# A change to a kernel

A Trainium2 kernel in raw Bass. Each change is traced through the code before it is run; then its result is given, and at the end why.

## The inputs

From the reference program:

~~~python
kernel_name = 'mk_vit_tower_d1_tok_img256_r4_be659f'
~~~

The reference program's inputs, by name, type and shape:

~~~text
x: float32 [16, 64, 128, 64]
L0_tok_W: float32 [64, 1152]
L0_attn_Wk: float32 [64, 64]
L0_attn_Wq: float32 [64, 64]
L0_attn_Wv: float32 [64, 64]
L0_attn_Wlr: float32 [64, 1]
L0_attn_blr: float32 [1]
L0_attn_Ws: float32 [2, 64, 64]
L0_attn_bs: float32 [2, 64]
L0_ffn_gate_w: float32 [64, 16]
L0_ffn_gate_b: float32 [16]
L0_ffn_w1: float32 [16, 64, 128]
L0_ffn_w2: float32 [16, 64, 128]
L0_ffn_w3: float32 [16, 128, 64]
~~~

## The kernel

This version passes the check below. Parts that the changes do not touch are left out, as marked.

~~~python
import concourse.bass as bass
from concourse import mybir
from contextlib import ExitStack
F32 = mybir.dt.float32
F32R = mybir.dt.float32r
BF16 = mybir.dt.bfloat16
U32 = mybir.dt.uint32
ALU = mybir.AluOpType
ACT = mybir.ActivationFunctionType
AX = mybir.AxisListType
B, C, T, V = 16, 64, 128, 64
D = 64
# ... lines 13 to 15 left out
G = 2
PAIRS = B // G
CH = 512
BLK = CH // 128
NT = BLK * G
Q = 4
RP = STRIDE // Q
SLOTS = NPATCH // 2 + 1
NE, HID = 16, 128
PICKS = 2
# ... lines 26 to 28 left out
ROW = 2 * D + 2
REGION = NTOK + 128
PAD_ROW = NE * REGION
NTILES = NTOK * PICKS // 128 + NE
GT = 4
# ... lines 34 to 54 left out
    put("keys", np.tile(NE - np.arange(NE) * 1.0, (128, 1)))
# ... lines 56 to 63 left out
def vit_tower(nc, x, tok_W, Wk, Wq, Wv, Wlr, blr, Ws, bs, gate_w, gate_b, w1, w2, w3, consts, out, debug=None):
    xs = nc.dram_tensor("routed_rows", (PAD_ROW + 128, ROW), F32, kind="Internal").ap()
    ys = nc.dram_tensor("expert_rows", (NTOK * PICKS, D), F32, kind="Internal").ap()
    ctx = ExitStack()
    with ctx:
        def sb(name, shape, dt=F32, at=ctx):
            return at.enter_context(nc.sbuf_tensor(name, shape, dt))
        def sem(name):
            return ctx.enter_context(nc.semaphore(name))
        def ps(name, at, shape=(128, CH)):
            return at.enter_context(nc.psum_tensor(name, list(shape), F32))
# ... lines 75 to 82 left out
        H = sb("H", [128, PAIRS, 2, CH])
        X = sb("X", [128, PAIRS, 2, CH])
# ... lines 85 to 103 left out
def phase_a(nc, ctx, sb, sem, ps, const, env):
    x, tok_W, Wk, Wq, Wv, Wlr, blr, Ws, bs, consts = (env[n] for n in "x tok_W Wk Wq Wv Wlr blr Ws bs consts".split())
    cst, ident, wkq, bias, hbias, H, X, grads, zsum = (env[n] for n in "cst ident wkq bias hbias H X grads zsum".split())
# ... lines 107 to 109 left out
    with ExitStack() as a:
# ... lines 111 to 115 left out
        hT, xt, sq, keys, s0, q0, x1, s1, q1, dd, tha, Z1, Z0, x1T, Z1T, Z0T = (two(n) for n in (
            "hT xt sq keys s0 q0 x1 s1 q1 dd tha Z1 Z0 x1T Z1T Z0T".split()))
        msum = sb("msum", [128, 2, NT], at=a)
        vsum = sb("vsum", [128, 2, NT], at=a)
        std = sb("std", [128, 2, NT], at=a)
        rstd = sb("rstd", [128, 2, NT], at=a)
# ... lines 122 to 127 left out
        x_in = [sem("x_in0"), sem("x_in1")]
        s_tok = [sem("s_tok0"), sem("s_tok1")]
# ... lines 130 to 135 left out
        def load_half(q, it, half):
            for g in range(G):
                b = it * G + g
                n = SLOTS if half == 0 else SLOTS - 1
                for rp in range(RP):
                    q.dma_start(xb[rp * C:(rp + 1) * C, half, g, 0:n, :],
                                x_rows[bass.ds(b, 1), rp, :, half * 8:half * 8 + n, :]).then_inc(x_in[half], 16)
                    if half == 1:
                        q.dma_start(xb[rp * C:(rp + 1) * C, half, g, n, :].rearrange("p (q v) -> p q v", q=Q),
                                    x_last[bass.ds(b, 1), T - 1, :, :].rearrange("a c v -> c a v").to_broadcast([C, Q, V])
                                    ).then_inc(x_in[half], 16)
        per_half = [16 * G * RP, 32 * G * RP]
        with nc.Block() as block:
            @block.sync
            def _(sp):
                sp.dma_start(cst[:, :], consts[:, :]).then_inc(c_in, 16)
                for r in range(RP):
                    sp.dma_start(tw[:, :, r, :], tw_src).then_inc(wt_in, 16)
                load_half(sp, 0, 0)
                load_half(sp, 0, 1)
                with sp.Fori(0, PAIRS - 1, 1) as it:
                    for half in range(2):
                        sp.wait_ge(s_tok[half], it + 1)
# ... lines 159 to 169 stand in the diff
                        pool.wait_ge(s["Tx1"], old)
                        pool.wait_ge(s["d1"], old)
                        pool.tensor_tensor(x1[:, c, :], keys[:, c, :], s0[:, c, :], ALU.add).then_inc(s["x1"], 1)
                    for c in range(2):
                        pool.wait_ge(s["d1"], n[c])
                        pool.wait_ge(s["a1"], n[c])
# ... lines 176 to 181 stand in the diff
                    for k, w in ((WK, Wk), (WV, Wv), (WQ, Wq), (W0, Ws[0]), (W1, Ws[1])):
                        act.dma_start(wkq[r, k, r], w).then_inc(w_in, 16)
                    act.dma_start(wlr[r, :], Wlr).then_inc(w_in2, 16)
                    for l in range(2):
# ... lines 186 to 196 stand in the diff
                        act.wait_ge(s["Th"], n[c])
                        if c == 0:
                            act.wait_ge(m_done, 2)
                        act.activation(H[:, bass.ds(it, 1), c, :], Bk[c][0][:, :], ACT.Copy).then_inc(s["Hs"], 1)
                    for c in range(2):
                        act.wait_ge(s["xc"], n[c])
# ... lines 203 to 209 stand in the diff
                        act.activation(X[:, bass.ds(it, 1), c, :], Bk[c][1][:, :], ACT.Copy).then_inc(s["X"], 1)
                    for c in range(2):
                        act.wait_ge(s["K"], n[c])
                        act.wait_ge(s["z0"], old)
                        act.wait_ge(s["x1"], old)
                        act.activation(keys[:, c, :], Bk[c][0][:, :], ACT.Copy).then_inc(s["keys"], 1)
                    for c in range(2):
                        act.wait_ge(s["z0"], n[c])
                        act.wait_ge(s["q0"], old)
                        act.wait_ge(s["Z0"], old)
                        act.activation(s0[:, c, :], Bk[c][1][:, :], ACT.Silu, bias=bias[:, 0:1])
                        act.activation(q0[:, c, :], Bk[c][1][:, :], ACT.Tanh, bias=hbias[:, 0:1], scale=0.5).then_inc(s["a0"], 1)
                    for c in range(2):
                        act.wait_ge(s["z1"], n[c])
                        act.wait_ge(s["d"], old)
                        act.wait_ge(s["Z1"], old)
                        act.activation(s1[:, c, :], Bk[c][0][:, :], ACT.Silu, bias=bias[:, 1:2])
                        act.activation(q1[:, c, :], Bk[c][0][:, :], ACT.Tanh, bias=hbias[:, 1:2], scale=0.5).then_inc(s["a1"], 1)
                    for c in range(2):
                        act.wait_ge(s["A"], n[c])
                        act.wait_ge(s["D"], old)
                        act.activation(tha[:, c, :], Bk[c][0][:, :], ACT.Tanh, bias=hbias[:, 2:3], scale=0.5).then_inc(s["tha"], 1)
                    for name, src, dst, bank, used in (("x1T", "Tx1", x1T, 0, "g1"), ("Z1T", "TZ1", Z1T, 1, "g1"),
                                                       ("Z0T", "TZ0", Z0T, 0, "g0")):
                        for c in range(2):
                            act.wait_ge(s[src], n[c])
                            act.wait_ge(s[used], old)
# ... lines 237 to 242 stand in the diff
                    return t.rearrange("p (t f) -> p t f", f=D)
                for oh in range(2):
                    dve.wait_ge(m_ps, oh + 1)
                    for r in range(RP):
                        rows = slice(r * C, (r + 1) * C)
                        src = (S[oh][rows, :] if oh < 2 else None).rearrange("p (o hh r q) -> p hh r q o", hh=2, r=RP, q=Q)
# ... lines 249 to 254 left out
                    r = slice(g * D, (g + 1) * D)
                    dve.tensor_copy(wkq[r, WA, r], wlr[r, :].to_broadcast([D, D]))
                dve.tensor_scalar(hbias[:, :], bias[:, :], 0.5, None, ALU.mult).then_inc(w_set, 1)
                dve.wait_ge(t_ps, 1)
# ... lines 259 to 267 stand in the diff
                        dve.tensor_reduce(msum[:, c, :], h, AX.X, ALU.add).then_inc(s["msum"], 1)
                    for c in range(2):
                        h = tiles(H[:, bass.ds(it, 1), c, :].rearrange("p a n -> p (a n)"))
                        dve.wait_ge(s["msum"], n[c])
                        dve.wait_ge(s["g0"], old)
# ... lines 273 to 279 stand in the diff
                    dve.wait_ge(s["rstd"], one)
                    for c in range(2):
                        dve.tensor_tensor(tiles(xt[:, c, :]), tiles(xt[:, c, :]), bc(rstd[:, c, :]), ALU.mult).then_inc(s["xt"], 1)
                    def slopes(sl, th, ready, p, q):
                        for c in range(2):
                            dve.wait_ge(s[ready], n[c])
                            dve.scalar_tensor_tensor(th[:, c, :], sl[:, c, :], -1.0, th[:, c, :], ALU.add, ALU.mult).then_inc(s[p], 1)
                        for c in range(2):
                            dve.wait_ge(s[p], n[c])
                            dve.scalar_tensor_tensor(th[:, c, :], sl[:, c, :], 1.0, th[:, c, :], ALU.add, ALU.subtract).then_inc(s[q], 1)
                    slopes(s0, q0, "a0", "p0", "q0")
                    for c in range(2):
                        dve.wait_ge(s["V"], n[c])
                        dve.wait_ge(s["x1"], n[c])
                        dve.wait_ge(s["Z1"], old)
                        dve.tensor_tensor(dd[:, c, :], x1[:, c, :], Bk[c][1][:, :], ALU.subtract).then_inc(s["d1"], 1)
                    slopes(s1, q1, "a1", "p1", "q1")
                    for c in range(2):
                        dve.wait_ge(s["tha"], n[c])
                        dve.wait_ge(s["d"], n[c])
                        dve.scalar_tensor_tensor(dd[:, c, :], tha[:, c, :], 1.0, dd[:, c, :], ALU.add, ALU.mult).then_inc(s["D"], 1)
                    for c in range(2):
                        dve.wait_ge(s["D"], n[c])
                        dve.wait_ge(s["q1"], n[c])
                        dve.wait_ge(s["TZ1"], old)
                        dve.scalar_tensor_tensor(Z1[:, c, :], q1[:, c, :], 1.0, dd[:, c, :], ALU.mult, ALU.mult,
                                                 accum_out=zsum[:, 0, bass.ds(it * 2 + c, 1)]).then_inc(s["Z1"], 1)
                    for c in range(2):
                        dve.wait_ge(s["dx"], n[c])
                        dve.wait_ge(s["TZ0"], old)
                        dve.tensor_tensor(Z0[:, c, :], dd[:, c, :], Bk[c][1][:, :], ALU.add).then_inc(s["E"], 1)
                    for c in range(2):
                        dve.wait_ge(s["E"], n[c])
                        dve.scalar_tensor_tensor(Z0[:, c, :], q0[:, c, :], 1.0, Z0[:, c, :], ALU.mult, ALU.mult,
                                                 accum_out=zsum[:, 1, bass.ds(it * 2 + c, 1)]).then_inc(s["Z0"], 1)
                    dve.wait_ge(s["g0"], n[1])
                    dve.wait_ge(s["gacc"], one)
# ... lines 317 to 322 stand in the diff
                            for g in range(G):
                                last = pe.matmul(S[half][g * D:(g + 1) * D, :].rearrange("p (m v) -> p m v", v=V), M[:, hh, q, :],
                                                 xb[:, half, g, hh:hh + 8, q * V:(q + 1) * V],
                                                 start=(hh == 0 and q == 0), stop=(hh == 1 and q == Q - 1))
                            if hh == 1 and q == Q - 1:
                                last.then_inc(s_tok[half], 1)
# ... lines 329 to 339 left out
                for half in range(2):
                    pe.wait_ge(x_in[half], per_half[half])
                    for _ in stage1(half):
                        pass
                pe.wait_ge(w_set, 2)
                def transposes(c, bank, src):
                    for k in range(BLK):
# ... lines 347 to 354 stand in the diff
                        return X[:, bass.ds(it, 1), c, :].rearrange("p a n -> p (a n)")
                    def t_h(c):
                        pe.wait_ge(s["hT"], n[c])
                        pe.wait_ge(s["Z0T"], old)
                        transposes(c, 0, hT).then_inc(s["Th"], 1)
                    def t_x(c):
                        pe.wait_ge(s["xt"], n[c])
                        transposes(c, 1, xt).then_inc(s["Tx"], 1)
                    def k_(c):
                        pe.wait_ge(s["X"], n[c])
                        mm(c, 0, WK, xk(c)).then_inc(s["K"], 1)
                    def z_0(c):
                        pe.wait_ge(s["keys"], n[c])
                        mm(c, 1, W0, keys[:, c, :]).then_inc(s["z0"], 1)
                    def z_1(c):
                        pe.wait_ge(s["x1"], n[c])
                        mm(c, 0, W1, x1[:, c, :]).then_inc(s["z1"], 1)
                    def v_(c):
                        pe.wait_ge(s["a0"], n[c])
# ... lines 374 to 377 left out
                    def dx(c):
                        pe.wait_ge(s["Z1"], n[c])
                        mm(c, 1, W1T, Z1[:, c, :]).then_inc(s["dx"], 1)
                    def t_x1(c):
                        pe.wait_ge(s["tha"], n[c])
                        transposes(c, 0, x1).then_inc(s["Tx1"], 1)
                    def t_z1(c):
                        pe.wait_ge(s["E"], n[c])
                        transposes(c, 1, Z1).then_inc(s["TZ1"], 1)
                    def t_z0(c):
                        pe.wait_ge(s["Z0"], n[c])
                        pe.wait_ge(s["x1T"], n[c])
                        transposes(c, 0, Z0).then_inc(s["TZ0"], 1)
                    def grad(c, slot, lhs, rhs, name):
                        for k in range(BLK):
                            cols = slice(k * 128, (k + 1) * 128)
                            last = pe.matmul(GB[:, slot, :], lhs[:, c, cols], rhs[:, c, cols],
                                             start=(c == 0 and k == 0), stop=(c == 1 and k == BLK - 1))
                        last.then_inc(s[name], 1)
# ... lines 397 to 403 stand in the diff
                        grad(c, 1, xt, Z0T, "g0")
                    steps = [t_h, t_x, k_, z_0, z_1, v_, a_, dx, t_x1, t_z1, t_z0, g_1, g_0]
                    fill = iter(())
                    for i, step in enumerate(steps):
                        for c in range(2):
                            step(c)
                            if more and i == 0 and c == 1:
                                pe.wait_ge(x_in[0], (it + 2) * per_half[0])
                                fill = stage1(0)
                            if more and i == 6 and c == 0:
                                for _ in fill:
                                    pass
                                pe.wait_ge(x_in[1], (it + 2) * per_half[1])
# ... lines 417 to 423 left out
def phase_g(nc, ctx, sb, sem, ps, const, env):
    wkq, bias, grads, zsum, fold, nW, nb = (env[n] for n in "wkq bias grads zsum fold nW nb".split())
    WK, W0, W1 = 0, 3, 4
    with ExitStack() as a:
# ... lines 428 to 430 left out
        par = sb("par", [128, 2, D + 1], at=a)
# ... lines 432 to 478 left out
def phase_b(nc, ctx, sb, sem, ps, const, env):
    wkq, H, X, nW, nb, bias, ident, xs, w12h, w12l, w3s, carry = (env[n] for n in
        "wkq H X nW nb bias ident xs w12h w12l w3s carry".split())
    WQ = 6
    J = NT * PICKS
    with ExitStack() as a:
# ... lines 485 to 492 left out
        q, s0, x1, s1, r, xt, sq, x2 = (two(n) for n in "bq bs0 bx1 bs1 br bxt bsq bx2".split())
        rows = [sb(f"rows{c}", [128, PICKS, NT, ROW], at=a) for c in range(2)]
        msum, vsum, std, rstd, m1, m2, dm, th, km = (two(n, NT) for n in "bm bv bstd brstd bm1 bm2 bdm bth bkm".split())
        L, ge = (two(n, NT * NE) for n in "bL bge".split())
        OH, SC, SL = (two(n, NE * J) for n in "bOH bSC bSL".split())
        base = two("bbase", NE)
        slotf = two("bslotf", J)
        slot = sb("bslot", [128, 2, J], U32, at=a)
        ids = sb("bids", [128, 2 * J], at=a)
        Bk = [[ps(f"bchain{c}{i}", a) for i in range(2)] for c in range(2)]
        RK = [ps(f"brank{c}", a, (128, 2, NE)) for c in range(2)]
# ... lines 504 to 509 stand in the diff
            def _(sp):
                for g in range(G):
                    rs = slice(g * D, (g + 1) * D)
                    for k, w in ((0, env["w1"]), (1, env["w2"])):
                        sp.dma_start(w12[rs, :, k * HID:(k + 1) * HID], w.rearrange("e d h -> d e h")).then_inc(w_in, 16)
                sp.dma_start(gb[:, :], env["gate_b"].rearrange("(a n) -> a n", a=1).to_broadcast([128, NE])).then_inc(w_in2, 16)
                sp.wait_ge(z, 1)
# ... lines 517 to 532 stand in the diff
                                    out=xs, out_offset=bass.IndirectOffsetOnAxis(ap=slot[:, c, t * PICKS + k:t * PICKS + k + 1], axis=0),
                                    in_=rows[c][:, k, t, :], in_offset=None).then_inc(sent[c], 16)
                for c in range(2):
# ... lines 536 to 545 stand in the diff
                        act.activation(q[:, c, :], Bk[c][0][:, :], ACT.Copy).then_inc(s["q"], 1)
# ... lines 547 to 575 stand in the diff
                    return t.unsqueeze(1).to_broadcast([128, NT, NE])
                def tiles(t, f=D):
                    return t.rearrange("p (t f) -> p t f", f=f)
                dve.wait_ge(z, 3)
                dve.tensor_copy(tri[:, :], const("tri"))
                dve.tensor_copy(ids[:, :], const("ids"))
                dve.tensor_copy(carry[:, :], first).then_inc(v0, 1)
# ... lines 583 to 590 stand in the diff
                        ins.then_inc(s["v"], 1)
                    step.count = 0
                    def after(name, c):
                        dve.wait_ge(s["v"], done + AT[name][c])
                    for c in range(2):
# ... lines 596 to 602 stand in the diff
                    for c in range(2):
                        dve.wait_ge(s["s1"], n[c])
                        step("r", c, dve.tensor_tensor(r[:, c, :], x1[:, c, :], s1[:, c, :], ALU.add))
                    def Hc(c):
                        return H[:, bass.ds(it, 1), c, :].rearrange("p a n -> p (a n)")
                    for c in range(2):
                        dve.wait_ge(s["T"], n[c])
# ... lines 610 to 615 stand in the diff
                        step("xc", c, dve.scalar_tensor_tensor(tiles(xt[:, c, :]), bc(msum[:, c, :]), -1.0 / D, tiles(Hc(c)), ALU.mult, ALU.add))
# ... lines 617 to 623 stand in the diff
                        after("rstd", c)
# ... lines 625 to 631 stand in the diff
                        step("lo", c, dve.tensor_tensor(rows[c][:, 0, :, D:2 * D], tiles(xt[:, c, :]), rows[c][:, 0, :, 0:D], ALU.subtract))
                    for c in range(2):
                        dve.wait_ge(s["LG"], n[c])
                        step("L", c, dve.tensor_tensor(tiles(L[:, c, :], NE), tiles(Bk[c][1][:, 0:NT * NE], NE), per_e(gb[:, :]), ALU.add))
                    for pick, m in ((0, m1), (1, m2)):
                        p = f"p{pick}"
                        for c in range(2):
                            after("L" if pick == 0 else "L2", c)
                            step(p + "m", c, dve.tensor_reduce(m[:, c, :], tiles(L[:, c, :], NE), AX.X, ALU.max))
# ... lines 641 to 660 left out
                        step("dm", c, dve.tensor_tensor(dm[:, c, :], m1[:, c, :], m2[:, c, :], ALU.subtract))
# ... lines 662 to 693 left out
                    for c in range(2):
                        after("pick", c)
                        step("slotf", c, dve.tensor_reduce(slotf[:, c, :], SL[:, c, :].rearrange("p (e j) -> p j e", j=J), AX.X, ALU.add))
                    for c in range(2):
                        after("slotf", c)
                        step("slot", c, dve.tensor_copy(slot[:, c, :], slotf[:, c, :]))
                    for c in range(2):
                        after("slot", c)
                        dve.tensor_scalar(ids[:, c * J:(c + 1) * J], ids[:, c * J:(c + 1) * J], float(PICKS * G * TOK), None,
                                          ALU.add).then_inc(s["slot"], 1)
                    dve.wait_ge(s["slot"], n[1])
# ... lines 705 to 717 stand in the diff
                                  start=True, stop=True).then_inc(s["Q"], 1)
                    for c in range(2):
                        pe.wait_ge(s["q"], n[c])
                        pe.wait_ge(s["v"], done)
                        pe.matmul(Bk[c][1][:, :], nW[:, 0, :], q[:, c, :], start=True, stop=True).then_inc(s["z0"], 1)
                    for c in range(2):
                        pe.wait_ge(s["v"], done + AT["x1"][c])
                        pe.matmul(Bk[c][0][:, :], nW[:, 1, :], x1[:, c, :], start=True, stop=True).then_inc(s["z1"], 1)
                    for name, bank, src, ready in (("T", 1, r, "r"), ("Tx", 0, xt, "x2")):
                        for c in range(2):
                            pe.wait_ge(s["v"], done + AT[ready][c])
# ... lines 729 to 731 left out
                    for c in range(2):
                        pe.wait_ge(s["x2T"], n[c])
# ... lines 734 to 741 left out
_STEPS = ("x1 wlo r h2 msum xc vsum rstd x2 hi lo L p0m p0ge p0key p0km p0oh L2 p1m p1ge p1key p1km p1oh dm scan cnt "
          "wt1 wt2 id").split()
AT = {name: (2 * i + 1, 2 * i + 2) for i, name in enumerate(_STEPS)}
_N = 2 * len(_STEPS)
AT["base"], AT["carry"] = (_N + 1, _N + 3), (_N + 2, _N + 4)
for _i, _name in enumerate(("sl", "pick", "slotf", "slot")):
    AT[_name] = (_N + 5 + 2 * _i, _N + 6 + 2 * _i)
K = _N + 12
def phase_c(nc, ctx, sb, sem, ps, const, env):
    ident, xs, ys, w12h, w12l, w3s, carry = (env[n] for n in "ident xs ys w12h w12l w3s carry".split())
    GROUPS = NTILES // (2 * GT)
    with ExitStack() as a:
        pad = sb("pad", [128, ROW], at=a)
        xt = [sb(f"cx{c}", [128, GT, ROW], at=a) for c in range(2)]
        tag = [sb(f"ctag{c}", [128, GT, 2], at=a) for c in range(2)]
        xT = sb("cxT", [128, 2, GT * 128], F32R, at=a)
        gl, hid, hT = (sb(n, [128, 2, GT * HID], at=a) for n in ("cgl", "chid", "chT"))
# ... lines 759 to 765 left out
        table = sb("table", [1, 2, NTILES], U32, at=a)
        padrow = sb("padrow", [1, NE], U32, at=a)
        E_, XR = 0, 1
        TP = [ps(f"ct{c}", a, (128, GT * 128)) for c in range(2)]
        HP = [ps(f"ch{c}", a, (128, GT, 2 * HID)) for c in range(2)]
        YP = [ps(f"cyp{c}", a, (128, GT, 128)) for c in range(2)]
# ... lines 772 to 777 stand in the diff
            def _(sp):
                sp.wait_ge(z, 2)
                sp.wait_ge(v, 2)
                sp.dma_start(xs[PAD_ROW:PAD_ROW + 128, :], pad[:, :]).then_inc(pads, 16)
                for e in range(NE):
                    row = sp.value_load(padrow[0:1, e:e + 1], min_val=0, max_val=PAD_ROW - 128)
# ... lines 784 to 803 stand in the diff
                                in_=y[c][:, t, :], in_offset=None, bounds_check=NTOK * PICKS - 1, oob_is_err=False).then_inc(y_out[c], 16)
                for c in range(2):
# ... lines 806 to 814 stand in the diff
                        act.activation(xT[:, c, :], TP[c][:, :], ACT.Copy).then_inc(s["xT"], 1)
                    for c in range(2):
                        act.wait_ge(s["H"], n[c])
                        act.wait_ge(s["hid"], old)
                        act.activation(gl[:, c, :].rearrange("p (t h) -> p t h", h=HID), HP[c][:, :, 0:HID], ACT.Silu).then_inc(s["gl"], 1)
                    for c in range(2):
                        act.wait_ge(s["T2"], n[c])
                        act.wait_ge(s["Y"], old)
# ... lines 823 to 828 stand in the diff
                dve.tensor_tensor(nd[:, :], nf[0:NE, :], ident[0:NE, 0:NE], ALU.mult).then_inc(v, 1)
                dve.wait_ge(v, 3)
                dve.tensor_reduce(ncol[:, :], nd[:, :], AX.X, ALU.add).then_inc(v, 1)
# ... lines 832 to 844 left out
                dve.wait_ge(p_, 2)
                dve.tensor_scalar(table[:, E_, :], TP[0][0:1, 0:NTILES], float(NE - 1), None, ALU.min)
                dve.scalar_tensor_tensor(xf[:, :], const("tile", 1), 128.0, TP[1][0:1, 0:NTILES], ALU.mult, ALU.add).then_inc(ef_done, 1)
# ... lines 848 to 858 stand in the diff
                        dve.wait_ge(s["T2"], old)
                        g = gl[:, c, :].rearrange("p (t h) -> p t h", h=HID)
                        dve.tensor_tensor(hid[:, c, :].rearrange("p (t h) -> p t h", h=HID), g, HP[c][:, :, HID:], ALU.mult).then_inc(s["hid"], 1)
                    for c in range(2):
                        dve.wait_ge(s["Y"], n[c])
                        dve.wait_ge(s["tag"], n[c])
                        dve.tensor_tensor(y[c][:, :, :], YP[c][:, :, 0:D], tag[c][:, :, 0:1].to_broadcast([128, GT, D]),
# ... lines 866 to 871 stand in the diff
                pe.matmul(TP[0][0:1, 0:NTILES], both[:, 0:1], GE[:, :], start=True, stop=True)
# ... lines 873 to 880 stand in the diff
                        for t in range(GT):
                            last = pe.transpose(TP[c][:, t * 128:(t + 1) * 128], xt[c][:, t, 0:2 * D], ident)
                        last.then_inc(s["T1"], 1)
                    es = []
                    for c in range(2):
                        pe.wait_ge(s["xT"], n[c])
                        pe.wait_ge(s["hid"], old)
                        es.append([])
                        for t in range(GT):
                            e = pe.value_load(table[0:1, E_, bass.ds(it * (2 * GT) + (c * GT + t), 1)], min_val=0, max_val=NE - 1)
# ... lines 891 to 894 left out
                        last.then_inc(s["H"], 1)
                    for c in range(2):
                        pe.wait_ge(s["hid"], n[c])
# ... lines 898 to 900 left out
                    for c in range(2):
                        pe.wait_ge(s["hT"], n[c])
                        pe.wait_ge(s["y"], old)
# ... lines 904 to 906 left out
                        last.then_inc(s["Y"], 1)
def phase_d(nc, ctx, sb, sem, ps, const, env):
    H, ys, out = env["H"], env["ys"], env["out"]
    y_v = ys.rearrange("(b v c k n2 p) f -> b c n2 v k (p f)", v=V, c=2, k=BLK, n2=2, p=PICKS)
    o_v = out.rearrange("b (v c k n2) f -> b c n2 v k f", v=V, c=2, k=BLK, n2=2)
    with ExitStack() as a:
        slots = [(par, c) for par in range(2) for c in range(2)]
        yb = {k: sb(f"yb{k[0]}{k[1]}", [128, G, BLK, PICKS, D], at=a) for k in slots}
        o = {k: sb(f"o{k[0]}{k[1]}", [128, BLK, G, D], at=a) for k in slots}
        y_in = {k: sem(f"d_in{k[0]}{k[1]}") for k in slots}
        o_out = {k: sem(f"d_out{k[0]}{k[1]}") for k in slots}
        part, summed = sem("d_part"), sem("d_sum")
        with nc.Block() as block:
            @block.sync
# ... lines 921 to 927 stand in the diff
                                sp.dma_start(yb[par, c][n2 * V:(n2 + 1) * V, g].rearrange("v k p f -> v k (p f)"),
# ... lines 929 to 951 stand in the diff
_INS = ["x", "L0_tok_W", "L0_attn_Wk", "L0_attn_Wq", "L0_attn_Wv", "L0_attn_Wlr", "L0_attn_blr", "L0_attn_Ws", "L0_attn_bs",
        "L0_ffn_gate_w", "L0_ffn_gate_b", "L0_ffn_w1", "L0_ffn_w2", "L0_ffn_w3"]
def kernel(**inputs):
# ... lines 955 to 969 left out
~~~

## The check

Each version is built for the chip and then run in the instruction-level simulator with its race detector on. The run must end, and the outputs must be finite and agree with the reference within bounds. A version can fail by a data race, a semaphore race, a deadlock, NaN or inf, wrong values, a read of memory that it has not written, or a refusal by the build. The simulator fills memory that was never written with NaN and refuses most reads of bytes that still belong to an earlier tile. The race detector takes semaphore waits and drains, with what follows from them, as order. Queue order serves between TensorE's matmuls and transposes, except in the row-tile case below; on another engine it does not order a compute instruction's write after an earlier compute instruction's read, whatever the distance. It also counts as data races, when nothing orders them, two engines on one PSUM bank and 32-partition quadrant, reads included; two matmuls from different row tiles of one tiling mode into one bank and quadrant; and two Pool instructions in which different Q7 cores both read or both write the same 16 partitions, the cores being counted from each operand's start partition. A wait on an engine's compute instruction covers its earlier compute instructions. Most reads of SBUF or PSUM bytes last written under another tensor's name are refused, padding included.

## Change 1, to the kernel above

~~~diff
--- before.py
+++ after.py
@@ -159,11 +159,13 @@
                         load_half(sp, it + 1, half)
             @block.gpsimd
             def _(pool):
+                for name in "x1 d".split():
+                    pool.sem_inc(s[name], 1)
                 pool.memset(wkq[:, :, :], 0.0).then_inc(zeroed, 1)
                 pool.memset(bias[:, 3:4], EPS_LN).then_inc(zeroed, 1)
                 with pool.Fori(0, PAIRS, 1) as it:
-                    n = [pool.snap(it * 2 + 1), pool.snap(it * 2 + 2)]
-                    old = pool.snap(it * 2)
+                    n = [pool.snap(it * 2 + 2), pool.snap(it * 2 + 3)]
+                    old = pool.snap(it * 2 + 1)
                     for c in range(2):
                         pool.wait_ge(s["keys"], n[c])
                         pool.wait_ge(s["a0"], n[c])
@@ -176,6 +178,8 @@
                         pool.tensor_tensor(dd[:, c, :], dd[:, c, :], s1[:, c, :], ALU.add).then_inc(s["d"], 1)
             @block.scalar
             def _(act):
+                for name in "hT Hs sq std X keys a0 a1 tha x1T Z1T Z0T".split():
+                    act.sem_inc(s[name], 1)
                 act.wait_ge(zeroed, 2)
                 for g in range(G):
                     r = slice(g * D, (g + 1) * D)
@@ -186,11 +190,11 @@
                         act.dma_start(bias[r, l:l + 1], bs[l, :].rearrange("(d a) -> d a", a=1)).then_inc(w_in2, 16)
                 act.dma_start(bias[:, 2:3], blr.rearrange("(a n) -> a n", a=1).to_broadcast([128, 1])).then_inc(w_in2, 16)
                 with act.Fori(0, PAIRS, 1) as it:
-                    n = [act.snap(it * 2 + 1), act.snap(it * 2 + 2)]
-                    one = act.snap(it + 1)
-                    old = act.snap(it * 2)
-                    for c in range(2):
-                        act.wait_ge(s_tok[c], one)
+                    n = [act.snap(it * 2 + 2), act.snap(it * 2 + 3)]
+                    one = act.snap(it + 2)
+                    old = act.snap(it * 2 + 1)
+                    for c in range(2):
+                        act.wait_ge(s_tok[c], it + 1)
                         act.wait_ge(s["Th"], old)
                         act.activation(hT[:, c, :], S[c][:, :], ACT.Copy).then_inc(s["hT"], 1)
                     for c in range(2):
@@ -203,7 +207,7 @@
                         act.wait_ge(s["vs"], old)
                         act.activation(sq[:, c, :], xt[:, c, :], ACT.Square).then_inc(s["sq"], 1)
                     act.wait_ge(s["vs"], n[1])
-                    act.wait_ge(s["rstd"], it)
+                    act.wait_ge(s["rstd"], it + 1)
                     act.activation(std[:, :, :], vsum[:, :, :], ACT.Sqrt, bias=bias[:, 3:4], scale=1.0 / D).then_inc(s["std"], 1)
                     for c in range(2):
                         act.wait_ge(s["Tx"], n[c])
@@ -237,6 +241,8 @@
                             act.activation(dst[:, c, :], Bk[c][bank][:, :], ACT.Copy).then_inc(s[name], 1)
             @block.vector
             def _(dve):
+                for name in "msum xc vs rstd xt p0 q0 d1 p1 q1 D Z1 E Z0 gacc".split():
+                    dve.sem_inc(s[name], 1)
                 def bc(t):
                     return t.unsqueeze(2).to_broadcast([128, NT, D])
                 def tiles(t):
@@ -259,9 +265,9 @@
                 dve.tensor_scalar(wkq[:, W1T, :], MB[:, 0:128], 0.5, None, ALU.mult).then_inc(w_set, 1)
                 dve.memset(grads[:, :, :], 0.0).then_inc(s["gacc"], 1)
                 with dve.Fori(0, PAIRS, 1) as it:
-                    n = [dve.snap(it * 2 + 1), dve.snap(it * 2 + 2)]
-                    old = dve.snap(it * 2)
-                    one = dve.snap(it + 1)
+                    n = [dve.snap(it * 2 + 2), dve.snap(it * 2 + 3)]
+                    old = dve.snap(it * 2 + 1)
+                    one = dve.snap(it + 2)
                     for c in range(2):
                         h = tiles(H[:, bass.ds(it, 1), c, :].rearrange("p a n -> p (a n)"))
                         dve.wait_ge(s["Hs"], n[c])
@@ -273,7 +279,7 @@
                         dve.scalar_tensor_tensor(tiles(xt[:, c, :]), bc(msum[:, c, :]), -1.0 / D, h, ALU.mult, ALU.add).then_inc(s["xc"], 1)
                     for c in range(2):
                         dve.wait_ge(s["sq"], n[c])
-                        dve.wait_ge(s["std"], it)
+                        dve.wait_ge(s["std"], it + 1)
                         dve.tensor_reduce(vsum[:, c, :], tiles(sq[:, c, :]), AX.X, ALU.add).then_inc(s["vs"], 1)
                     dve.wait_ge(s["std"], one)
                     dve.reciprocal(rstd[:, :, :], std[:, :, :]).then_inc(s["rstd"], 1)
@@ -317,6 +323,8 @@
                     dve.tensor_tensor(grads[:, :, :], grads[:, :, :], GB[:, :, :], ALU.add).then_inc(s["gacc"], 1)
             @block.tensor
             def _(pe):
+                for name in "Th Tx K z0 z1 V A dx Tx1 TZ1 TZ0 g1 g0".split():
+                    pe.sem_inc(s[name], 1)
                 def stage1(half):
                     for hh in range(2):
                         for q in range(Q):
@@ -347,8 +355,8 @@
                         last = pe.transpose(Bk[c][bank][:, k * 128:(k + 1) * 128], src[:, c, k * 128:(k + 1) * 128], ident)
                     return last
                 def body(it, more):
-                    n = [pe.snap(it * 2 + 1), pe.snap(it * 2 + 2)] if more else [it * 2 + 1, it * 2 + 2]
-                    old = pe.snap(it * 2) if more else it * 2
+                    n = [pe.snap(it * 2 + 2), pe.snap(it * 2 + 3)] if more else [it * 2 + 2, it * 2 + 3]
+                    old = pe.snap(it * 2 + 1) if more else it * 2 + 1
                     def mm(c, bank, w, mov):
                         return pe.matmul(Bk[c][bank][:, :], wkq[:, w, :], mov, start=True, stop=True)
                     def xk(c):
@@ -397,7 +405,7 @@
                     def g_1(c):
                         pe.wait_ge(s["x1T"], n[c])
                         pe.wait_ge(s["Z1T"], n[c])
-                        pe.wait_ge(s["gacc"], pe.snap(it + 1) if more else it + 1)
+                        pe.wait_ge(s["gacc"], pe.snap(it + 2) if more else it + 2)
                         grad(c, 0, x1T, Z1T, "g1")
                     def g_0(c):
                         pe.wait_ge(s["Z0T"], n[c])
@@ -504,6 +512,7 @@
         w_in, w_in2, z, z2, v0 = sem("bw_in"), sem("bw_in2"), sem("b_zero"), sem("b_gate_in"), sem("b_set")
         s = {n: sem("b_" + n) for n in ("Q q z0 s0 z1 s1 T h2 sq std hi x2 Tx x2T LG th cnt RK slot half2 w_hi w_lo v".split())}
         sent = [sem("b_sent0"), sem("b_sent1")]
+        free = [sem("b_free0"), sem("b_free1")]
         keys, mask, first = const("keys"), const("mask"), const("first")
         with nc.Block() as block:
             @block.sync
@@ -517,16 +526,23 @@
                 for g in range(G):
                     sp.dma_start(wg[g * D:(g + 1) * D, g * NE:(g + 1) * NE], env["gate_w"]).then_inc(z2, 16)
                 sp.dma_start(w3s[:, 0:NE * D].rearrange("h (e o) -> h e o", o=D), env["w3"].rearrange("e h o -> h e o")).then_inc(w_in2, 16)
+                for c in range(2):
+                    sp.sem_inc(free[c], 1)
+                with sp.Fori(0, PAIRS, 1) as it:
+                    for c in range(2):
+                        sp.wait_ge(sent[c], (it + 1) * (16 * J))
+                        sp.sem_inc(free[c], 1)
             @block.gpsimd
             def _(pool):
                 pool.memset(wg[:, :], 0.0).then_inc(z, 1)
                 pool.memset(w3s[:, NE * D:], 0.0).then_inc(z, 1)
                 pool.memset(ones[:, :], 1.0).then_inc(z, 1)
                 with pool.Fori(0, PAIRS, 1) as it:
-                    n = [pool.snap(it * 2 + 1), pool.snap(it * 2 + 2)]
+                    n = [pool.snap(it * 2 + 2), pool.snap(it * 2 + 3)]
                     for c in range(2):
                         pool.wait_ge(s["slot"], n[c])
                         pool.wait_ge(s["half2"], n[c])
+                        pool.wait_ge(z, 3)
                         for t in range(NT):
                             for k in range(PICKS):
                                 pool.indirect_dma_start(
@@ -536,10 +552,12 @@
                     pool.wait_ge(sent[c], 16 * J * PAIRS)
             @block.scalar
             def _(act):
+                for name in "q s0 s1 sq std x2T half2 th w_hi".split():
+                    act.sem_inc(s[name], 1)
                 act.wait_ge(w_in, 16 * 2 * G)
                 with act.Fori(0, PAIRS, 1) as it:
-                    n = [act.snap(it * 2 + 1), act.snap(it * 2 + 2)]
-                    old = act.snap(it * 2)
+                    n = [act.snap(it * 2 + 2), act.snap(it * 2 + 3)]
+                    old = act.snap(it * 2 + 1)
                     for c in range(2):
                         act.wait_ge(s["Q"], n[c])
                         act.wait_ge(s["s0"], old)
@@ -547,29 +565,31 @@
                     act.activation(w12h[:, bass.ds(it * 2, 2), :], w12[:, bass.ds(it * 2, 2), :], ACT.Copy).then_inc(s["w_hi"], 1)
                     for c in range(2):
                         act.wait_ge(s["z0"], n[c])
-                        act.wait_ge(s["v"], it * K)
+                        act.wait_ge(s["v"], it * K + 1)
                         act.activation(s0[:, c, :], Bk[c][1][:, :], ACT.Silu, bias=nb[:, 0:1]).then_inc(s["s0"], 1)
                     for c in range(2):
                         act.wait_ge(s["z1"], n[c])
                         act.activation(s1[:, c, :], Bk[c][0][:, :], ACT.Silu, bias=nb[:, 1:2]).then_inc(s["s1"], 1)
                     for c in range(2):
-                        act.wait_ge(s["v"], it * K + AT["xc"][c])
+                        act.wait_ge(s["v"], it * K + 1 + AT["xc"][c])
                         act.activation(sq[:, c, :], xt[:, c, :], ACT.Square).then_inc(s["sq"], 1)
-                    act.wait_ge(s["v"], it * K + AT["vsum"][1])
+                    act.wait_ge(s["v"], it * K + 1 + AT["vsum"][1])
                     act.activation(std[:, :, :], vsum[:, :, :], ACT.Sqrt, bias=bias[:, 3:4], scale=1.0 / D).then_inc(s["std"], 1)
                     for c in range(2):
                         act.wait_ge(s["Tx"], n[c])
                         act.wait_ge(s["LG"], old)
                         act.activation(x2[:, c, :], Bk[c][0][:, :], ACT.Copy).then_inc(s["x2T"], 1)
                     for c in range(2):
-                        act.wait_ge(s["v"], it * K + AT["lo"][c])
-                        act.wait_ge(sent[c], it * 16 * J)
+                        act.wait_ge(s["v"], it * K + 1 + AT["lo"][c])
+                        act.wait_ge(free[c], it + 1)
                         act.activation(rows[c][:, 1, :, 0:2 * D], rows[c][:, 0, :, 0:2 * D], ACT.Copy).then_inc(s["half2"], 1)
                     for c in range(2):
-                        act.wait_ge(s["v"], it * K + AT["dm"][c])
+                        act.wait_ge(s["v"], it * K + 1 + AT["dm"][c])
                         act.activation(th[:, c, :], dm[:, c, :], ACT.Tanh, scale=0.5).then_inc(s["th"], 1)
             @block.vector
             def _(dve):
+                for name in "v slot".split():
+                    dve.sem_inc(s[name], 1)
                 def bc(t, n=D):
                     return t.unsqueeze(2).to_broadcast([128, NT, n])
                 def per_e(t):
@@ -583,8 +603,8 @@
                 dve.wait_ge(v0, 1)
                 dve.wait_ge(w_in2, 32)
                 with dve.Fori(0, PAIRS, 1) as it:
-                    n = [dve.snap(it * 2 + 1), dve.snap(it * 2 + 2)]
-                    done = dve.snap(it * K)
+                    n = [dve.snap(it * 2 + 2), dve.snap(it * 2 + 3)]
+                    done = dve.snap(it * K + 1)
                     def step(name, c, ins):
                         assert AT[name][c] == step.count + 1, (name, c, step.count)
                         step.count += 1
@@ -596,7 +616,7 @@
                         dve.wait_ge(s["q"], n[c])
                         dve.wait_ge(s["s0"], n[c])
                         step("x1", c, dve.tensor_tensor(x1[:, c, :], q[:, c, :], s0[:, c, :], ALU.add))
-                    dve.wait_ge(s["w_hi"], it + 1)
+                    dve.wait_ge(s["w_hi"], it + 2)
                     for c in range(2):
                         e = bass.ds(it * 2 + c, 1)
                         step("wlo", c, dve.tensor_tensor(w12l[:, e, :], w12[:, e, :], w12h[:, e, :].bitcast(F32), ALU.subtract))
@@ -610,6 +630,7 @@
                         step("h2", c, dve.tensor_tensor(Hc(c), Hc(c), Bk[c][1][:, :], ALU.add))
                     for c in range(2):
                         after("h2", c)
+                        dve.wait_ge(v0, 1)
                         step("msum", c, dve.tensor_reduce(msum[:, c, :], tiles(Hc(c)), AX.X, ALU.add))
                     for c in range(2):
                         after("msum", c)
@@ -617,7 +638,7 @@
                     for c in range(2):
                         dve.wait_ge(s["sq"], n[c])
                         step("vsum", c, dve.tensor_reduce(vsum[:, c, :], tiles(sq[:, c, :]), AX.X, ALU.add))
-                    dve.wait_ge(s["std"], it + 1)
+                    dve.wait_ge(s["std"], it + 2)
                     for c in range(2):
                         step("rstd", c, dve.reciprocal(rstd[:, c, :], std[:, c, :]))
                     for c in range(2):
@@ -625,7 +646,7 @@
                         step("x2", c, dve.tensor_tensor(tiles(xt[:, c, :]), tiles(xt[:, c, :]), bc(rstd[:, c, :]), ALU.mult))
                     for c in range(2):
                         after("x2", c)
-                        dve.wait_ge(sent[c], it * 16 * J)
+                        dve.wait_ge(free[c], it + 1)
                         step("hi", c, dve.tensor_copy(rows[c][:, 0, :, 0:D].bitcast(F32R), tiles(xt[:, c, :])))
                     for c in range(2):
                         after("hi", c)
@@ -705,13 +726,15 @@
                     assert step.count == K, step.count
             @block.tensor
             def _(pe):
+                for name in "Q z0 z1 T Tx LG RK".split():
+                    pe.sem_inc(s[name], 1)
                 pe.wait_ge(v0, 1)
                 pe.wait_ge(z2, 32)
                 pe.wait_ge(z, 3)
                 with pe.Fori(0, PAIRS, 1) as it:
-                    n = [pe.snap(it * 2 + 1), pe.snap(it * 2 + 2)]
-                    old = pe.snap(it * 2)
-                    done = pe.snap(it * K)
+                    n = [pe.snap(it * 2 + 2), pe.snap(it * 2 + 3)]
+                    old = pe.snap(it * 2 + 1)
+                    done = pe.snap(it * K + 1)
                     for c in range(2):
                         pe.wait_ge(s["x2T"], old)
                         pe.matmul(Bk[c][0][:, :], wkq[:, WQ, :], X[:, bass.ds(it, 1), c, :].rearrange("p a n -> p (a n)"),
@@ -772,6 +795,7 @@
         v, p_, z, pads, ef_done = sem("c_vec"), sem("c_pe"), sem("c_zero"), sem("c_pads"), sem("c_rowf")
         x_in = [sem("c_in0"), sem("c_in1")]
         y_out = [sem("c_out0"), sem("c_out1")]
+        free = [sem("c_free0"), sem("c_free1")]
         s = {n: sem("c_" + n) for n in "T1 xT tag H gl hid T2 hT Y y".split()}
         with nc.Block() as block:
             @block.sync
@@ -784,20 +808,29 @@
                     sp.dma_start(xs[bass.ds(row, 128), :], pad[:, :]).then_inc(pads, 16)
                 sp.wait_ge(pads, 16 * (NE + 1))
                 sp.wait_ge(v, 10)
-                with sp.Fori(0, GROUPS, 1) as it:
+                def load(it, c):
+                    for t in range(GT):
+                        row = sp.value_load(table[0:1, XR, bass.ds(it * (2 * GT) + (c * GT + t), 1)], min_val=0, max_val=PAD_ROW)
+                        sp.dma_start(xt[c][:, t, :], xs[bass.ds(row, 128), :]).then_inc(x_in[c], 16)
+                for c in range(2):
+                    load(0, c)
+                    sp.sem_inc(free[c], 1)
+                with sp.Fori(1, GROUPS, 1) as it:
                     for c in range(2):
                         sp.wait_ge(s["T1"], it * 2 + c)
                         sp.wait_ge(s["tag"], it * 2 + c)
-                        for t in range(GT):
-                            row = sp.value_load(table[0:1, XR, bass.ds(it * (2 * GT) + (c * GT + t), 1)], min_val=0, max_val=PAD_ROW)
-                            sp.dma_start(xt[c][:, t, :], xs[bass.ds(row, 128), :]).then_inc(x_in[c], 16)
+                        load(it, c)
+                    for c in range(2):
+                        sp.wait_ge(y_out[c], it * (16 * GT))
+                        sp.sem_inc(free[c], 1)
             @block.gpsimd
             def _(pool):
                 pool.memset(pad[:, 0:2 * D + 1], 0.0).then_inc(z, 1)
                 pool.memset(pad[:, 2 * D + 1:], 2.0).then_inc(z, 1)
                 with pool.Fori(0, GROUPS, 1) as it:
                     for c in range(2):
-                        pool.wait_ge(s["y"], it * 2 + (c + 1))
+                        pool.wait_ge(s["y"], it * 2 + (c + 2))
+                        pool.wait_ge(z, 2)
                         for t in range(GT):
                             pool.indirect_dma_start(
                                 out=ys, out_offset=bass.IndirectOffsetOnAxis(ap=tag[c][:, t, 1:2].bitcast(U32), axis=0),
@@ -806,9 +839,11 @@
                     pool.wait_ge(y_out[c], 16 * GT * GROUPS)
             @block.scalar
             def _(act):
+                for name in "xT gl hT".split():
+                    act.sem_inc(s[name], 1)
                 with act.Fori(0, GROUPS, 1) as it:
-                    n = [act.snap(it * 2 + 1), act.snap(it * 2 + 2)]
-                    old = act.snap(it * 2)
+                    n = [act.snap(it * 2 + 2), act.snap(it * 2 + 3)]
+                    old = act.snap(it * 2 + 1)
                     for c in range(2):
                         act.wait_ge(s["T1"], n[c])
                         act.wait_ge(s["H"], old)
@@ -823,6 +858,8 @@
                         act.activation(hT[:, c, :], TP[c][:, :], ACT.Copy).then_inc(s["hT"], 1)
             @block.vector
             def _(dve):
+                for name in "tag hid y".split():
+                    dve.sem_inc(s[name], 1)
                 dve.tensor_scalar(padrow[:, :], carry[0:1, :], 1.0, None, ALU.add).then_inc(v, 1)
                 dve.tensor_tensor(nf[:, :], carry[:, :], const("first"), ALU.subtract).then_inc(v, 1)
                 dve.wait_ge(v, 2)
@@ -848,11 +885,11 @@
                 dve.wait_ge(ef_done, 1)
                 dve.tensor_scalar(table[:, XR, :], xf[:, :], float(PAD_ROW), None, ALU.min).then_inc(v, 1)
                 with dve.Fori(0, GROUPS, 1) as it:
-                    n = [dve.snap(it * 2 + 1), dve.snap(it * 2 + 2)]
-                    old = dve.snap(it * 2)
+                    n = [dve.snap(it * 2 + 2), dve.snap(it * 2 + 3)]
+                    old = dve.snap(it * 2 + 1)
                     for c in range(2):
                         dve.wait_ge(x_in[c], (it + 1) * (16 * GT))
-                        dve.wait_ge(y_out[c], it * (16 * GT))
+                        dve.wait_ge(free[c], it + 1)
                         dve.tensor_copy(tag[c][:, :, :].bitcast(U32), xt[c][:, :, 2 * D:].bitcast(U32)).then_inc(s["tag"], 1)
                     for c in range(2):
                         dve.wait_ge(s["gl"], n[c])
@@ -866,6 +903,8 @@
                                           ALU.mult).then_inc(s["y"], 1)
             @block.tensor
             def _(pe):
+                for name in "T1 H T2 Y".split():
+                    pe.sem_inc(s[name], 1)
                 pe.wait_ge(v, 7)
                 pe.matmul(YP[0][0:NE, 0, 0:1], const("incl", NE), nt[:, :], start=True, stop=True).then_inc(p_, 1)
                 pe.wait_ge(v, 9)
@@ -873,8 +912,8 @@
                 pe.matmul(TP[1][0:1, 0:NTILES], both[:, 1:2], GE[:, :], start=True, stop=True).then_inc(p_, 1)
                 pe.wait_ge(v, 10)
                 with pe.Fori(0, GROUPS, 1) as it:
-                    n = [pe.snap(it * 2 + 1), pe.snap(it * 2 + 2)]
-                    old = pe.snap(it * 2)
+                    n = [pe.snap(it * 2 + 2), pe.snap(it * 2 + 3)]
+                    old = pe.snap(it * 2 + 1)
                     for c in range(2):
                         pe.wait_ge(x_in[c], (it + 1) * (16 * GT))
                         pe.wait_ge(s["hT"], old)
@@ -921,7 +960,7 @@
             def _(sp):
                 with sp.Fori(0, PAIRS // 2, 1) as i:
                     for j, (par, c) in enumerate(slots):
-                        sp.wait_ge(summed, i * 4)
+                        sp.wait_ge(summed, i * 4 + 1)
                         for g in range(G):
                             b = bass.ds(i * 4 + (par * 2 + g), 1)
                             for n2 in range(2):
@@ -929,23 +968,26 @@
                                              y_v[b, c, n2, :, :, :]).then_inc(y_in[par, c], 16)
             @block.scalar
             def _(act):
+                for k in slots:
+                    act.sem_inc(o_out[k], 1)
                 with act.Fori(0, PAIRS // 2, 1) as i:
                     for j, (par, c) in enumerate(slots):
-                        act.wait_ge(summed, i * 4 + (j + 1))
+                        act.wait_ge(summed, i * 4 + (j + 2))
                         for g in range(G):
                             b = bass.ds(i * 4 + (par * 2 + g), 1)
                             for n2 in range(2):
                                 act.dma_start(o_v[b, c, n2, :, :, :], o[par, c][n2 * V:(n2 + 1) * V, :, g, :]).then_inc(o_out[par, c], 16)
                 for k in slots:
-                    act.wait_ge(o_out[k], 64 * (PAIRS // 2))
+                    act.wait_ge(o_out[k], 64 * (PAIRS // 2) + 1)
             @block.vector
             def _(dve):
+                dve.sem_inc(summed, 1)
                 with dve.Fori(0, PAIRS // 2, 1) as i:
                     for j, (par, c) in enumerate(slots):
                         h = H[:, bass.ds(i * 2 + par, 1), c, :].rearrange("p a (k g f) -> p (a k) g f", g=G, f=D)
                         yk = [yb[par, c][:, :, :, p, :].rearrange("p g k f -> p k g f") for p in range(PICKS)]
                         dve.wait_ge(y_in[par, c], (i + 1) * 64)
-                        dve.wait_ge(o_out[par, c], i * 64)
+                        dve.wait_ge(o_out[par, c], i * 64 + 1)
                         dve.tensor_tensor(o[par, c][:, :, :, :], h, yk[0], ALU.add).then_inc(part, 1)
                         dve.wait_ge(part, i * 4 + (j + 1))
                         dve.tensor_tensor(o[par, c][:, :, :, :], o[par, c][:, :, :, :], yk[1], ALU.add).then_inc(summed, 1)
~~~

### Trace

1. Hunks in order.
- Phase A Pool, Activation, Vector, TensorE: each engine does `sem_inc(s[name], 1)` for the names it increments; `n`, `old`, `one` rise by one; `s_tok` is waited with `it + 1`; `rstd` and `std` waits become `it + 1`; the `gacc` wait becomes `it + 2`.
- Phase B: new semaphores `free[0..1]`; a sync loop turns `sent` into `free`; pre-increments on `s`; `v` thresholds gain 1; extra waits on `z` and `v0`.
- Phase C: `free` again; `load(0, c)` is peeled out of the sync loop, which now starts at 1; all ten `s` names get pre-increments.
- Phase D: `summed` and the four `o_out` start at 1; their waits gain 1.
No buffer, shape or bank changes.

2. Phase A names. Is every shifted semaphore raised exactly once? Pool takes x1 and d. Activation takes hT Hs sq std X keys a0 a1 tha x1T Z1T Z0T. Vector takes msum xc vs rstd xt p0 q0 d1 p1 q1 D Z1 E Z0 gacc. TensorE takes Th Tx K z0 z1 V A dx Tx1 TZ1 TZ0 g1 g0. Each name in the printed waits (`keys`, `a0`, `Tx1`, `d1`, `a1`, `vs`, `g1`, `g0`, `dx`, `E` and the rest) sits in one list, and that list belongs to the engine whose instructions carry its `then_inc`.

3. Phase A values. Trip 0: `old` = 1, `n` = 2, 3. `act.wait_ge(s["Th"], 1)` is met by TensorE's first increment; hT goes to 2 after c=0; `pe.wait_ge(s["hT"], 2)` passes. Trip 3: `old` = 7, which is 1 + 6 completions; `n` = 8, 9. Trip 7 in TensorE's non-`more` form: `it * 2 + 2` = 16, and hT has then 1 + 14 + 1 = 16. All counts equal the former meaning.
Single-count names: `std` is waited at `one` = it + 2, the 1 plus it + 1 activations. `act.wait_ge(s["rstd"], it + 1)` means it reciprocals, as before. `gacc` has 1 from `sem_inc` and 1 from the memset, so at trip 0 the value 2 meets both `dve` `one` = 2 and TensorE's `it + 2` = 2; after trip 0's add it is 3, wanted at trip 1.
`s_tok` is not pre-raised, and Activation now waits `it + 1`, while the sync wait also stays `it + 1`. Consistent.

4. Could a pre-increment let a wait pass early or cause a stall? Each stands first in its engine's block body, ahead of `act.wait_ge(zeroed, 2)` and of every other wait there, so no engine can block before giving it. It runs on the sequencer before anything later is dispatched, so an engine's own completion on that semaphore comes afterwards. The PSUM page's caution about sequencer increments concerns signalling earlier engine work; here the 1 stands for no work at all, so that caution does not bite.
For a wait of 1 on trip 0 to be met by something else, say Th, the first transpose would have to run; it needs hT, which follows that wait. For c=1 a Th of 2 also satisfies 1, harmless as the value only grows and both increments are ordered on TensorE.

5. Phase B names. Activation raises q s0 s1 sq std x2T half2 th w_hi; Vector raises v and slot; TensorE raises Q z0 z1 T Tx LG RK. The names h2, hi, x2, cnt, w_lo are not raised; no printed line waits on them, since those points go through `v` and `AT`. Lines 641 to 693 and 729 to 741 are partly left out; waits there cannot be read, beyond that they would use the shifted `n`, `old` and `done`.
`v`: 29 steps give `_N` = 58 and K = 70. Value after Vector's trip-0 step k is 1 + k; `after` waits `done + AT` = 1 + AT; Activation waits `it * K + 1 + AT["xc"][c]`. Trip 1: `done` = 71 = 1 + 70. `slot` trip 0: first add makes 2, second 3; `n[1]` = 3. Pool waits `n[c]` = 2, 3. `w_hi` and `std` are waited `it + 2` with one activation per trip plus 1. All agree.

6. Phase B `free`. J = 16, so 256 per trip per c on `sent`. Sync gives 1 before its loop; at trip it it waits `(it + 1) * 256` and adds 1. Trip 0: Activation and Vector need `free` >= 1. Trip 1: need 2, given after `sent` = 256, all of trip 0's scatters. Can trip 1's scatters add to `sent` before that wait is met, so that the total mixes two trips? They need `half2` at `n[c]` for trip 1, which follows `act.wait_ge(free[c], 2)`. No mixing.
Deadlock question: sync trip it waits sent[0] then sent[1]; both need only slot and half2 of the same trip, whose waits ask for `free` from sync trip it - 1. The chain descends to the initial 1. Reuse of `rows[c]`: scatter reads end, `sent`, sync wait, `free`, then Vector's `hi` and Activation's copy; transitive order through sync holds.
`pool.wait_ge(z, 3)` follows Pool's own three increments; `dve.wait_ge(v0, 1)` repeats a met wait.

7. Phase C loads. The first `load(0, c)` uses a Python index, `bass.ds(c * GT + t, 1)`, after `sp.wait_ge(v, 10)`, so `table` is written; int starts for `bass.ds` occur already in `load_half(sp, 0, 0)`.
From trip 1: `sp.wait_ge(s["T1"], it * 2 + c)`, not shifted. T1 is 1 + completions, so at it=1, c=0 the wait 2 means one completion: trip 0, c=0's transposes. At c=1, 3 means two completions. Exactly the last read of `xt[c]`. `tag` likewise, as its copies run c=0 then c=1. The seeming omission is the right count, tighter than before and still sufficient.
At it=33 (272 tiles, 34 groups) c=1: 67 = 1 + 66. Right.
`x_in[c]` at `(it + 1) * 64`: the next load into it needs both T1 and tag of that trip, so neither waiter sees mixed increments.

8. Phase C `free`. After loads of trip it, sync waits `y_out[c]` >= it * 64 and raises `free` to it + 1; Vector's tag copy of trip it asks for it + 1. Trip 0: 1 from the peel. Trip 1: sync needs y_out = 64, trip 0's scatters, whose y depends on trip 0 loads only. Trip 33: `free` = 34, asked 34. Sync gives x_in before blocking on y_out, so TensorE and Vector have their data; no cycle. Pool's `it * 2 + (c + 2)` matches y = 1 + count. The `tag` and `y` buffers are both protected, since y's multiply waits on `tag`, itself behind `free`.

9. Phase D. `summed` starts at 1: sync waits 4i + 1, Activation 4i + j + 2, both one more than the completions needed. `part` is unshifted and its wait unshifted.
`o_out`: Activation does `sem_inc(o_out[k], 1)` and then four DMAs of 16 per trip. Vector waits 64i + 1; trip 1: 65, all four full. The end wait is 257. The DMA page advises a dedicated semaphore that is 0 at first DMA use and waits at multiples of 16. Here it starts at 1. Does that break the arithmetic? The DMAs for a slot are issued only after `summed`, after Vector's wait; with 1 fixed below, 65 is reached only with all 64 landed, and no newer DMA can fill in. Functionally exact. Whether a builder check refuses an odd start, the Trainium skill does not say; this is a residual risk.

10. Space: semaphores only. Four new ones; the printed sets are about 42 + 23 + 10 names plus a few dozen, well under 256 on the core, of which some are reserved. No operand changed engine.

11. Weighing. Every printed threshold matches its pre-increment, the two relays preserve order without a cycle, and nothing reads unwritten bytes. The riskiest access is the rewrite of `rows[c]` and `tag[c]` behind `free`, closed by `sp.wait_ge(sent[c], (it + 1) * (16 * J))` and `sp.wait_ge(y_out[c], it * (16 * GT))` before each `sem_inc`. The lesser doubt is the start at 1 of `o_out`. The forecast is that the version passes.

Verdict before the run: it passes the check (chance of passing: 77 in 100).

### Result

The version passed the check.

## Why change 1 passed

A near version deadlocked:

~~~text
DeadlockException: Deadlock detected!
simulate(): machine quiescent with 6 timeline(s) still parked — deadlock:
  Core 0: SP waits for DVE, DVE waits for SP.
  The program has branches, so an instruction said to be still to come may never run.
  Core 0: SP is stuck at I-3028 (FusedRegOps, just before kernel.py:813): c_tag (Sem203) is 3 and must be >= 4. DVE I-2261 (TensorCopy, kernel.py:893) adds 1 on each pass of its loop, and DVE is stuck in that loop at I-2261; 1 more instruction would add to it.
[cut]
~~~

From that version to this one:

~~~diff
--- before.py
+++ after.py
@@ -818,6 +818,6 @@
                 with sp.Fori(1, GROUPS, 1) as it:
                     for c in range(2):
-                        sp.wait_ge(s["T1"], it * 2 + (c + 1))
-                        sp.wait_ge(s["tag"], it * 2 + (c + 1))
+                        sp.wait_ge(s["T1"], it * 2 + c)
+                        sp.wait_ge(s["tag"], it * 2 + c)
                         load(it, c)
                     for c in range(2):
~~~

The sync engine's phase C loop is where a cycle comes most easily. It loads both halves of a trip before it raises `free`, and Vector's tag copy waits `dve.wait_ge(free[c], it + 1)`. The load for c=1 must therefore not wait for a tag copy of its own trip.

`tag` starts at 1. At it=1, c=1, `sp.wait_ge(s["tag"], it * 2 + c)` asks for 3, which is the initial 1 plus trip 0's two copies. The second of them is also the last copy out of `xt[1]`, so together with the `T1` wait it protects the buffer as well.

The near version asked for `it * 2 + (c + 1)`, which is 4 there: trip 1's c=0 copy as well. That copy needs `free[0]` at 2, which sync raises only after both loads. The message shows this: `c_tag` is 3 and must be at least 4, and Vector is stuck at I-2261, the TensorCopy that would add to it. That I-2261 waits on `free` is likely; the cut message does not show it.

The rule comes from the code: a wait ahead of a signal must not need work that waits for that signal. The lines blamed are the near version's; here the smaller threshold keeps them safe.

The trace in hindsight. The forecast was right. Step 7 decided it: at it=1, c=1 the wait for 3 means two completions. Its words "tighter than before" hold only of the margin: counted in completions, the wait asks for one fewer (at it=1, c=0 one, formerly two).

Step 8's "no cycle" is true, but it tests only the `y_out` wait and the data. It leaves out the sync engine's `tag` wait ahead of `free`, where the near version broke.

Step 10's "well under 256" rests on an incomplete total; the message prints Sem203 for `c_tag`. Step 5 noted waits in left-out lines that could not be read. The pass settles, for the builder and simulator, the odd start of `o_out` in step 9 and the semaphore space; a run on a chip is not run.

To carry over. When semaphores gain an initial count and a relay such as `free` is added, recount each wait that stands ahead of the relay's increment in completions, and check that none needs work which itself waits for that increment.
